# A change to a kernel

A Trainium2 kernel in raw Bass. Each change is traced through the code before it is run; then its result is given, and at the end why.

## The inputs

The reference program's inputs, by name, type and shape:

~~~text
x: float32 [128, 64, 128]
ctx_1024: float32 [128, 64, 128]
mask_BxS2_bf0: bool [128, 64]
L0_xattn_Wq: float32 [128, 1024]
L0_xattn_Wk: float32 [128, 1024]
L0_xattn_Wv: float32 [128, 1024]
L0_xattn_Wo: float32 [1024, 128]
L0_xattn_bo: float32 [128]
L0_ffn_ln_g: float32 [128]
L0_ffn_ln_b: float32 [128]
L0_ffn_rW: float32 [128, 8]
L0_ffn_rb: float32 [8]
L0_ffn_W1: float32 [8, 128, 256]
L0_ffn_b1: float32 [8, 256]
L0_ffn_W2: float32 [8, 256, 128]
L0_ffn_b2: float32 [8, 128]
~~~

## The kernel

This version passes the check below. Parts that the changes do not touch are left out, as marked.

~~~python
from contextlib import ExitStack
import concourse.bass as bass
from concourse import mybir
F32 = mybir.dt.float32
F32R = mybir.dt.float32r
BF16 = mybir.dt.bfloat16
U8 = mybir.dt.uint8
I32 = mybir.dt.int32
ALU = mybir.AluOpType
ACT = mybir.ActivationFunctionType
AX_X = mybir.AxisListType.X
P = 128
LN_EPS = 1e-5
# ... lines 14 to 16 left out
RING = 4
KEYS = [f"K{h}" for h in range(16)]
PREP = ["ZA", "ZB", "CA", "CB"]
# ... lines 20 to 34 left out
    return len(order) if who is None else sum(unit_owner(name)[who] for name in order)
class Group:
    def __init__(self, order, started, before):
        self.order, self.started, self.before = order, started, before
    def _count(self, who, n):
        if not self.started:
            return total(PREP + self.order[:n], who) if self.order is not PREP else total(self.order[:n], who)
        return total(PREP + ORDER_FIRST, who) + total(ORDER, who) * self.before + total(self.order[:n], who)
    def done(self, name, who=None):
        return self._count(who, self.order.index(name) + 1)
    def freed(self, name):
        n = self.order.index(name) - RING
        before = self.order[n] if n >= 0 else PREP[n]
# ... lines 48 to 50 left out
        return who, self._count(who, 0) - total(PREP[len(PREP) + n + 1:], who)
    def bank(self, name):
        return self.order.index(name) % RING
def xattn_ffn_kernel(nc, x, ctx_in, mask, Wq, Wk, Wv, Wo, bo, ln_g, ln_b, rW, rb, W1, b1, W2, b2, out):
    B, S, D = x.shape
    INNER = Wq.shape[1]
    DH = 64
    H = INNER // DH
    E, _, HF = W1.shape
    FC = HF // P
    NP = B * S // P
    GP = 4
    NG = NP // GP
    TG = GP * P
# ... lines 65 to 68 left out
    assert S == 64 and D == P and H == 16 and E == 8 and FC == 2 and NG == 16 and NT % 4 == 0
# ... lines 70 to 74 left out
    with ExitStack() as es:
        def sb(name, shape, dt=F32):
            return es.enter_context(nc.sbuf_tensor(name, shape, dt))
        def sem(name):
            return es.enter_context(nc.semaphore(name))
        xs = sb("xs", [P, NP, D])
        c_in = sb("c_in", [P, GP, D])
        z = sb("z", [P, GP, D])
        zT = sb("zT", [P, TG])
        cTh = sb("cTh", [P, TG], F32R)
# ... lines 85 to 94 left out
        B1, B2 = FC * D, FC * D + FC
        experts = sb("experts", [P, E, 2 * HF + B2 + D])
        upper_b = sb("upper_b", [P, P], BF16)
        ones_b = sb("ones_b", [P, P], BF16)
        ident = sb("ident", [P, P])
# ... lines 100 to 104 left out
        rb_b = sb("rb_b", [P, E])
        rW_s = sb("rW_s", [P, E])
        vec_rows = sb("vec_rows", [E * FC + 2, P])
        vec_cols = sb("vec_cols", [P, E * FC + 2])
        b1c = vec_cols[:, 0:E * FC]
        gc = vec_cols[:, E * FC:E * FC + 1]
        bc = vec_cols[:, E * FC + 1:E * FC + 2]
        bc_wide = sb("bc_wide", [P, P])
        b1_sum = sb("b1_sum", [P, E * FC])
        rW_g = sb("rW_g", [P, E])
        rb_sum = sb("rb_sum", [P, E])
        rank = sb("rank", [P, E])
        region = sb("region", [P, E])
# ... lines 118 to 121 left out
        norm = [dict(st=sb(f"st{i}", [P, GP, 6]), mv=sb(f"mv{i}", [P, GP, 2]), ve=sb(f"ve{i}", [P, GP]),
                     rs=sb(f"rs{i}", [P, GP]), nm=sb(f"nm{i}", [P, GP])) for i in range(3)]
# ... lines 124 to 129 left out
        next_slot = sb("next_slot", [P, E])
# ... lines 131 to 135 left out
        idle = sb("idle", [P, 1])
        idle_p = sb("idle_p", [P, 1])
        wq_s = kf[:, 0:2, :]
        wk_s = kf[:, 2:4, :]
        wv_s = kf[:, 4:6, :]
        wo_s = kf[:, 6:8, :].rearrange("p a (j n) -> p (a j) n", n=D)
# ... lines 142 to 145 left out
        w1_raw = vf[1][:, :, :, :].rearrange("p a j n -> p (a j n)").rearrange("p (e f) -> p e f", f=HF)
# ... lines 147 to 169 left out
        w_f = [part(B2 + D) for _ in range(DEEP)]
# ... lines 171 to 175 left out
        hid = [p[:, 8 * i:8 * i + 8, :].rearrange("p h s -> p (h s)").rearrange("p (c t) -> p c t", c=FC)
               for p in pr for i in range(2)]
        w_r = [Ah[:, 4 * i:4 * i + 4, :].rearrange("p h d -> p (h d)") for i in range(DEEP)]
        z_hi = [c[:, TILE * i:TILE * (i + 1)] for c in (cTh, cTl) for i in range(2)]
# ... lines 180 to 184 left out
        pad_ix = sb("pad_ix", [P, DEEP, TJ])
        k_tile = sb("k_tile", [P, NB_MAX])
        slots = nc.dram_tensor("slots", [REGION * E + TILE, D + 2], F32, kind="Internal").ap()
        mixed = nc.dram_tensor("mixed", [2 * B * S + DEEP * TILE, D], F32, kind="Internal").ap()
        bank = [es.enter_context(nc.psum_tensor(f"bank{i}", [P, 512], F32)) for i in range(8)]
        ring = bank[0:RING]
# ... lines 191 to 197 stand in the diff
            sem(n) for n in ("mrow_ok", "mk_ps", "mk_ok", "cq_ok", "vec_ps", "vec_ok", "w1_ok"))
        unit = sem("unit")
        act_ev = sem("act_ev")
        dve_ev = sem("dve_ev")
        c_hi = sem("c_hi")
        sc_ps = sem("sc_ps")
# ... lines 204 to 211 left out
        st_ok = sem("st_ok")
        rs_ok = sem("rs_ok")
        z_ok = sem("z_ok")
        bo_ok = sem("bo_ok")
        nl_ok, nx_ok, nz_ok = (sem(n) for n in ("nl_ok", "nx_ok", "nz_ok"))
# ... lines 217 to 226 left out
        fold_ps, fold_ok = sem("fold_ps"), sem("fold_ok")
# ... lines 228 to 239 left out
        block = es.enter_context(nc.Block())
        ROUTE = 23
        def group_of(g, first=False):
            return Group(ORDER_FIRST, False, 0) if first else Group(ORDER, True, g - 1)
        start = Group(PREP, False, 0)
        TAIL_UNIT, TAIL_ACT, TAIL_DVE = (
# ... lines 246 to 255 stand in the diff
            for e in range(E):
                sp.dma_start(experts[:, e, 2 * HF:2 * HF + FC * D].rearrange("p (c n) -> p c n", n=D),
                             W2[e].rearrange("(c p) n -> p c n", p=P)).then_inc(ld_e, 16)
            sp.wait_ge(consts, CONSTS)
            sp.dma_start(slots[E * REGION:E * REGION + TILE, :].rearrange("(j p) c -> p j c", p=P),
                         pad_rows[:, :, :]).then_inc(pad_ok, 16)
            sp.wait_ge(unit, start.done("CB"))
            sp.dma_start(xs[:, GP:2 * GP, :], x_t[:, GP:2 * GP, :]).then_inc(ld_g, 16)
            sp.dma_start(c_in[:, :, :], c_t[:, GP:2 * GP, :]).then_inc(ld_g, 16)
            sp.wait_ge(unit, group_of(0, True).done("CB"))
            sp.dma_start(xs[:, 2 * GP:3 * GP, :], x_t[:, 2 * GP:3 * GP, :]).then_inc(ld_g, 16)
            sp.dma_start(c_in[:, :, :], c_t[:, 2 * GP:3 * GP, :]).then_inc(ld_g, 16)
            with sp.Fori(3, NG) as g:
                sp.wait_ge(unit, group_of(g - 2).done("CB"))
                sp.dma_start(xs[:, bass.ds(g * GP, GP), :], x_t[:, bass.ds(g * GP, GP), :]).then_inc(ld_g, 16)
                sp.dma_start(c_in[:, :, :], c_t[:, bass.ds(g * GP, GP), :]).then_inc(ld_g, 16)
            sp.wait_ge(tab, TAB_NEXT)
            for e in range(E):
                row = sp.value_load(next_i[0:1, e:e + 1], min_val=0, max_val=REGION * E - TILE)
                sp.dma_start(slots[bass.ds(row, TILE), :].rearrange("(j p) c -> p j c", p=P),
                             pad_rows[:, :, :]).then_inc(pad_ok, 16)
            sp.wait_ge(pad_ok, 16 * (E + 1))
            sp.wait_ge(sent, 32 * GP * NG)
            sp.wait_ge(tab, TAB_ALL)
            def load_tile(s, buf):
                row = sp.value_load(tile_row_i[0:1, bass.ds(s, 1)], min_val=0, max_val=REGION * E)
                sp.dma_start(zin[buf], slots[bass.ds(row, TILE), :].rearrange("(j p) c -> p j c", p=P)).then_inc(
# ... lines 283 to 285 left out
            with sp.Fori(1, NT // DEEP) as ss:
                for buf in range(DEEP):
                    s = DEEP * ss + buf
                    sp.wait_ge(ct_ps, s - DEEP + 1)
                    sp.wait_ge(yi_st, 2 * (s - DEEP) + 2)
                    load_tile(s, buf)
            for buf in range(DEEP):
                sp.wait_ge(out_s[buf], 16 * TJ * (NT // DEEP))
            def load_y(g, buf):
                for k in range(2):
                    sp.dma_start(y_in[buf][:, k], mixed[bass.ds(k * NTOK + g * TG, TG), :].rearrange(
# ... lines 297 to 299 left out
            with sp.Fori(0, NG // 4 - 1) as gg:
                for buf in range(4):
                    g = 4 * gg + buf
                    sp.wait_ge(fin, 2 * GP * g + 2 * GP)
                    sp.dma_start(out_t[:, bass.ds(g * GP, GP), :], xs[:, bass.ds(g * GP, GP), :]).then_inc(stored, 16)
                    load_y(g + 4, buf)
            for g in range(NG - 4, NG):
                sp.wait_ge(fin, 2 * GP * g + 2 * GP)
                sp.dma_start(out_t[:, g * GP:g * GP + GP, :], xs[:, g * GP:g * GP + GP, :]).then_inc(stored, 16)
            sp.wait_ge(stored, 16 * NG)
        @block.gpsimd
        def _(pool):
            pool.memset(ident[:, :], 0.0).then_inc(consts, 1)
# ... lines 313 to 320 left out
            for e in range(E):
                pool.memset(rank[:, e:e + 1], float(E - e)).then_inc(consts, 1)
                pool.memset(region[:, e:e + 1], float(REGION * e)).then_inc(consts, 1)
# ... lines 324 to 333 left out
            pool.affine_select(out=ident[:, :], in_=ident[:, :], compare_op=ALU.not_equal, fill=1.0,
# ... lines 335 to 344 left out
            def before_scatter():
                pool.tensor_tensor(idle_p[:, :], half[:, 0:1], half[:, 0:1], ALU.mult).then_inc(idle_ok, 1)
            def prep(g):
                pool.wait_ge(st_ok, 9 * g + 9)
                pool.tensor_tensor(norm[0]["rs"][:, :], norm[0]["ve"][:, :], half[:, :], ALU.pow).then_inc(rs_ok, 1)
                pool.wait_ge(z_ok, GP * g + GP)
                pool.tensor_tensor(xs[:, bass.ds(g * GP, GP), :], xs[:, bass.ds(g * GP, GP), :],
                                   bo_b[:, :].unsqueeze(1).to_broadcast([P, GP, D]), ALU.add).then_inc(bo_ok, 1)
            def x1_deviation(r):
                pool.wait_ge(s1_ok, 9 * r + 9)
                pool.tensor_tensor(norm[1]["rs"][:, :], norm[1]["ve"][:, :], half[:, :], ALU.pow).then_inc(r1_ok, 1)
            def z2_deviation(r):
                pool.wait_ge(s2_ok, 9 * r + 9)
                pool.tensor_tensor(norm[2]["rs"][:, :], norm[2]["ve"][:, :], half[:, :], ALU.pow).then_inc(r2_ok, 1)
                pool.wait_ge(xp_ok, GP * r + GP)
                pool.tensor_tensor(xs[:, bass.ds(r * GP, GP), :], xs[:, bass.ds(r * GP, GP), :], xp[:, :, :],
                                   ALU.add).then_inc(base_ok, 1)
            def next_tokens(r):
                pool.wait_ge(sent, 32 * GP * r)
                pool.tensor_tensor(zrow[:, :, D], zrow[:, :, D], group_step[:, :], ALU.add).then_inc(tok_ok, 1)
# ... lines 365 to 376 left out
            pool.wait_ge(ld_v, 16 * 7)
# ... lines 378 to 419 left out
        def _(act):
            act.dma_start(mask_raw[:, :, :], mask.rearrange("(n two) s -> two n s", two=2)).then_inc(ld_m, 16)
            act.dma_start(vec_rows[0:E * FC, :], b1.rearrange("e (c p) -> (e c) p", p=P)).then_inc(ld_v, 16)
            act.dma_start(vec_rows[E * FC:E * FC + 1, :], ln_g.rearrange("(a d) -> a d", a=1)).then_inc(ld_v, 16)
            act.dma_start(vec_rows[E * FC + 1:E * FC + 2, :], ln_b.rearrange("(a d) -> a d", a=1)).then_inc(ld_v, 16)
            act.dma_start(bo_b[:, :], bo.rearrange("(a d) -> a d", a=1).to_broadcast([P, D])).then_inc(ld_v, 16)
# ... lines 426 to 431 stand in the diff
                               bank[k].rearrange("p (j n) -> p j n", n=P), ACT.Copy).then_inc(pro_tc, 1)
            Ap = Ah[:, :, :].rearrange("p (q two) d -> p two q d", two=2)
            for k in range(8):
                act.wait_ge(pro_m, k + 1)
                src = bank[k].rearrange("p (j n) -> p j n", n=D)
                if k < 4:
                    act.activation(Ap[:, k // 2, 4 * (k % 2):4 * (k % 2) + 4, :], src, ACT.Copy,
                                   scale=DH ** -0.5).then_inc(pro_h, 1)
# ... lines 440 to 458 stand in the diff
                    act.wait_ge(s2_ok, 9 * r)
                apply_norm(lambda t: xp[:, t, :], lambda t: xs[:, r * GP + t, :], norm[1], nx_ok, r, xp_ok)
            def z2_norm(r, rows=zrow, first=False):
                if not first:
                    act.wait_ge(sent, 32 * GP * r)
                apply_norm(lambda t: rows[:, t, 0:D], lambda t: xp[:, t, :], norm[2], nz_ok, r, zn_ok)
            def r_units(done, banks):
                for k in range(2):
                    act.wait_ge(unit, done[k])
                    act.activation(z2T[:, 256 * k:256 * k + 256], ring[banks[k]][:, 0:256],
                                   ACT.Copy).then_inc(act_ev, 1)
# ... lines 470 to 472 left out
            def t_unit(n, par, t):
# ... lines 474 to 476 left out
                act.activation(pT[:, 4 * t:4 * t + 4, :], t_ps.rearrange("p (j n) -> p j n", n=P),
                               ACT.Copy).then_inc(t_ev, 1)
# ... lines 479 to 482 left out
            def group(g, first=False, last=False):
                gr, r = group_of(g, first), g - 1
                for h, name in enumerate(KEYS):
                    if unit_owner(name)[0]:
                        act.wait_ge(unit, gr.done(name))
                        act.activation(kf[:, h, :], ring[gr.bank(name)][:, :], ACT.Copy).then_inc(act_ev, 1)
                    if not first and h in (1, 4):
                        t_unit(GP * g - 1, 1, (h - 1) // 3)
                    if not first and h == 12:
                        x1_norm(r, first=isinstance(g, int) and g == 1)
                for i in range(GP):
                    n, par = GP * g + i, i % 2
                    if not last and i == 3:
                        z_norm(g + 1)
                    for k, name in enumerate(values(i)):
                        act.wait_ge(unit, gr.done(name))
                        if k == 0 and not (first and i < 2):
                            act.wait_ge(att_ps, 2 * n - 2)
                        if first and k == 0 and i < 2:
                            act.wait_ge(w1_ok, 6)
                            act.wait_ge(mk_ps, 8)
                        par_h, q4 = k // 2, k % 2
                        for b in range(2):
                            act.activation(vf[par][64 * par_h:64 * par_h + 64, b, 4 * q4:4 * q4 + 4, :],
                                           ring[gr.bank(name)][64 * b:64 * b + 64, :].rearrange(
                                               "p (j n) -> p j n", n=D), ACT.Copy).then_inc(act_ev, 1)
                        if k == 0:
# ... lines 510 to 512 left out
                            if not first and i == 1:
                                r_units([gr.done("RA"), gr.done("RB")], [gr.bank("RA"), gr.bank("RB")])
                        if k == 1:
                            exp_half(n, par, 1)
                            if not first and i == 0:
                                z2_norm(r, first=isinstance(g, int) and g == 1)
                            if i > 0:
                                t_unit(n - 1, 1 - par, 1)
                    if not first and i == 2:
# ... lines 522 to 528 stand in the diff
            with act.Fori(2, NG - 1) as g:
                group(g)
            group(NG - 1, last=True)
            for t in range(2):
                t_unit(NP - 1, 1, t)
            x1_norm(NG - 1)
            z2_norm(NG - 1, zlast, first=True)
            r_units([TAIL_UNIT + 1, TAIL_UNIT + 2], [0, 1])
            r_exp(NG - 1)
            def hi_part(s, deep):
# ... lines 539 to 541 left out
                act.activation(z_hi[deep], bank[deep % 2][:, 0:TILE], ACT.Copy).then_inc(ch_hi, 1)
            def hidden(s, deep):
# ... lines 544 to 546 left out
                for c in range(FC):
                    act.activation(hid[deep][:, c, :], bank[2 + deep % 2][:, c * TILE:(c + 1) * TILE], ACT.Gelu,
                                   bias=w_f[deep][:, B1 + c:B1 + c + 1]).then_inc(gl_ok, 1)
# ... lines 550 to 558 left out
                    hi_part(DEEP * ss + k, k)
                    hidden(DEEP * ss + k - 1, (k - 1) % DEEP)
            hidden(NT - 1, DEEP - 1)
        @block.tensor
        def _(pe):
            def split_product(ps, lh, ll, rh, rl):
                pe.matmul(ps, lh, rh, start=True, stop=False)
# ... lines 566 to 590 stand in the diff
                    rhs = wT[rows, 0, j, :] if k < 4 else wo_s[rows, j, :]
                    last = pe.matmul(bank[k][:, q * D:(q + 1) * D], lhs, rhs, start=True, stop=True)
                last.then_inc(pro_m, 1)
            pe.wait_ge(mrow_ok, 2)
            for k in range(8):
# ... lines 596 to 602 stand in the diff
            def prep_units(gr, g, names, free=True):
                for name in names:
                    k = PREP.index(name)
                    if free:
                        ring_free(gr, name)
                    if k == 0:
                        pe.wait_ge(z_ok, GP * g + GP)
                    if k == 2:
                        pe.wait_ge(ld_g, 32 * g + 32)
                    for t in range(2):
                        tile = 2 * (k % 2) + t
                        src = z[:, tile, :] if k < 2 else c_in[:, tile, :]
                        last = pe.transpose(ring[gr.bank(name)][:, t * P:(t + 1) * P], src, ident[:, :])
                    last.then_inc(unit, 1)
            def r_transposes(r, k, ps, rows=zrow):
                pe.wait_ge(zn_ok, GP * r + GP)
                for t in range(2):
                    last = pe.transpose(ps[:, t * P:(t + 1) * P], rows[:, 2 * k + t, 0:D], ident[:, :])
                last.then_inc(unit, 1)
            def r_logits(ps):
                for t in range(GP):
                    last = pe.matmul(ps[:, t * E:(t + 1) * E], z2T[:, t * P:(t + 1) * P], rW_g[:, :],
                                     start=True, stop=True)
                last.then_inc(unit, 1)
            def r_ranks(r, ps):
# ... lines 628 to 630 left out
                for t in range(GP - 1):
                    later = GP - 1 - t
                    pe.matmul(ps[:, (t + 1) * E:GP * E].rearrange("p (t e) -> p t e", e=E), ones_b[:, :],
                              chosen_b[:, t, :].unsqueeze(1).to_broadcast([P, later, E]),
# ... lines 635 to 638 left out
                last.then_inc(unit, 1)
            def t_half(n, par, t):
# ... lines 641 to 643 left out
                for q in range(4):
                    j = 4 * t + q
                    last = pe.transpose(t_ps[:, q * P:(q + 1) * P],
                                        pr[par][:, 2 * j:2 * j + 2, :].rearrange("p a s -> p (a s)"), ident[:, :])
# ... lines 648 to 658 left out
            def scores(g, i, hf):
                n = GP * g + i
                if True:
# ... lines 662 to 664 left out
                    mrow = mask_b[:, n, :].unsqueeze(1).to_broadcast([P, 8, S])
                    pe.matmul(heads, ident_b[:, :], mrow, start=True, stop=False, skip_group_check=True)
                    for b in range(2):
                        cols = slice(i * P + 64 * b, i * P + 64 * b + 64)
                        last = pe.matmul(heads[64 * b:64 * b + 64], zT[:, cols], kf[:, 8 * hf:8 * hf + 8, cols],
                                         start=False, stop=True, skip_group_check=True)
                    last.then_inc(sc_ps, 1)
            def value_unit(gr, i, k):
# ... lines 673 to 676 left out
                split_product(ring[gr.bank(name)][:, :].rearrange("p (j n) -> p j n", n=D),
                              cTh[:, toks], cTl[:, toks], Nh[heads], Nl[heads]).then_inc(unit, 1)
            def group(g, first=False, last=False):
                gr, r = group_of(g, first), g - 1
                pe.wait_ge(dve_ev, gr._count(1, 0))
                for h, name in enumerate(KEYS):
                    ring_free(gr, name)
                    split_product(ring[gr.bank(name)][:, :], Ah[:, h, :], Al[:, h, :],
                                  cTh[:, :], cTl[:, :]).then_inc(unit, 1)
                    if not first:
                        if h == 1:
                            t_half(GP * g - 1, 1, 0)
                        if h == 4:
                            attend(GP * g - 1, 1, 0)
                            t_half(GP * g - 1, 1, 1)
                        if h == 7:
# ... lines 693 to 698 stand in the diff
                    scores(g, i, 0)
                    value_unit(gr, i, 0)
                    if i == 0:
                        pe.wait_ge(act_ev, gr.done("K15", 0))
                        pe.wait_ge(dve_ev, gr.done("K15", 1))
                    scores(g, i, 1)
# ... lines 705 to 708 left out
                    if i == 1 and not first:
                        for k, name in enumerate(("RA", "RB")):
                            ring_free(gr, name)
                            r_transposes(r, k, ring[gr.bank(name)])
                    t_half(n - 1, 1 - par, 0)
                    value_unit(gr, i, 1)
                    pe.wait_ge(act_ev, gr.done(values(i - 1)[3], 0))
                    if i < GP - 1:
                        attend(n - 1, 1 - par, 0)
                        if i == 1 and not first:
                            ring_free(gr, "RL")
                            pe.wait_ge(act_ev, gr.done("RB", 0))
                            r_logits(ring[gr.bank("RL")])
                        if i == 2 and not first:
                            ring_free(gr, "RX")
                            r_ranks(r, ring[gr.bank("RX")])
# ... lines 725 to 728 left out
                    else:
                        t_half(n - 1, 1 - par, 1)
                        value_unit(gr, i, 2)
                        value_unit(gr, i, 3)
                        if not last:
                            prep_units(gr, g + 1, PREP[:2])
                        attend(n - 1, 1 - par, 0)
# ... lines 736 to 742 stand in the diff
                group(g)
            group(NG - 1, last=True)
            for t in range(2):
                t_half(NP - 1, 1, t)
            pe.wait_ge(act_ev, TAIL_ACT)
            attend(NP - 1, 1, 0)
            attend(NP - 1, 1, 1)
            pe.wait_ge(dve_ev, TAIL_DVE)
            for k in range(2):
                r_transposes(NG - 1, k, ring[k], zlast)
            pe.wait_ge(act_ev, TAIL_ACT + 2)
            r_logits(ring[2])
            r_ranks(NG - 1, ring[3])
            def rows_t(s, deep):
# ... lines 757 to 759 left out
                for j in range(TJ):
                    last = pe.transpose(bank[deep % 2][:, j * P:(j + 1) * P], zin[deep][:, j, 0:D], ident[:, :])
                last.then_inc(ct_ps, 1)
            def up(s, deep):
                pe.wait_ge(cl_lo, s + 1)
                pe.wait_ge(wc_ok, 2 * s + 2)
                if not isinstance(s, int) or s >= 2:
                    pe.wait_ge(gl_ok, FC * (s - 1))
                for c in range(FC):
                    last = split_product(bank[2 + deep % 2][:, c * TILE:(c + 1) * TILE],
                                         w_r[deep][:, c * P:(c + 1) * P], w_r[deep][:, HF + c * P:HF + (c + 1) * P],
                                         z_hi[deep], z_lo[deep])
                last.then_inc(up_ps, 1)
            def down(s, deep):
                pe.wait_ge(gl_ok, FC * (s + 1))
                if not isinstance(s, int) or s >= 2:
                    pe.wait_ge(yv_ok, s - 1)
                for j in range(TJ):
                    for c in range(FC):
                        last = pe.matmul(bank[4 + deep % 2][:, j * D:(j + 1) * D],
                                         hid[deep][:, c, j * P:(j + 1) * P], w_f[deep][:, c * D:(c + 1) * D],
                                         start=(c == 0), stop=(c == FC - 1))
# ... lines 782 to 790 left out
                for k in range(DEEP):
                    rows_t(DEEP * ss + k, k)
                    up(DEEP * ss + k - 1, (k - 1) % DEEP)
                    down(DEEP * ss + k - 2, (k - 2) % DEEP)
            up(NT - 1, DEEP - 1)
            down(NT - 2, DEEP - 2)
# ... lines 797 to 817 stand in the diff
                dve.tensor_copy(experts[:, :, 0:HF].bitcast(F32R), w1_raw).then_inc(w1_ok, 1)
# ... lines 819 to 824 stand in the diff
                                  ALU.mult).then_inc(mrow_ok, 1)
            dve.wait_ge(consts, CONSTS)
            for b in range(2):
                dve.tensor_copy(causal_q[64 * b:64 * b + 64, :],
                                causal[64 * b:64 * b + 64, 64 * b:64 * b + 64]).then_inc(cq_ok, 1)
            Ahp = Ah[:, :, :].rearrange("p (q two) d -> p two q d", two=2)
            Alp = Al[:, :, :].rearrange("p (q two) d -> p two q d", two=2)
            for k in range(8):
                dve.wait_ge(pro_h, k + 1)
                src = bank[k].rearrange("p (j n) -> p j n", n=D)
                js = slice(4 * (k % 2), 4 * (k % 2) + 4)
                if k < 4:
                    dve.scalar_tensor_tensor(out=Alp[:, k // 2, js, :], in0=src, scalar=DH ** -0.5,
                                             in1=Ahp[:, k // 2, js, :].bitcast(F32), op0=ALU.mult,
                                             op1=ALU.subtract).then_inc(pro_l, 1)
# ... lines 840 to 866 stand in the diff
                    dve.tensor_tensor(cTl[:, 256 * k:256 * k + 256], ring[gr.bank(name)][:, 0:256],
                                      cTh[:, 256 * k:256 * k + 256].bitcast(F32), ALU.subtract).then_inc(dve_ev, 1)
            def add_attention(n):
                dve.wait_ge(att_ps, 2 * n + 2)
                dve.tensor_tensor(xs[:, n, :], o_ps[:, 0:D], xs[:, n, :], ALU.add).then_inc(att_ok, 1)
            def shift_half(n, par, t):
                hs = slice(8 * t, 8 * t + 8)
                src = s_ps[t][:, :].rearrange("p (h s) -> p h s", s=S)
                dve.wait_ge(sc_ps, 2 * n + t + 1)
                dve.reduce_max(mx[:, par, hs], src, AX_X).then_inc(sm_st, 1)
                dve.wait_ge(sm_st, 6 * n + t + 1)
                dve.tensor_tensor(pr[par][:, hs, :], src, mx[:, par, hs].unsqueeze(2).to_broadcast([P, 8, S]),
                                  ALU.subtract).then_inc(shifted, 1)
            def normalize_half(n, par, t):
# ... lines 881 to 886 left out
                dve.tensor_tensor(pr[par][:, hs, :], pr[par][:, hs, :],
                                  ri[:, par, hs].unsqueeze(2).to_broadcast([P, 8, S]), ALU.mult).then_inc(probs, 1)
            wide_ranks = rank[:, :].unsqueeze(1).to_broadcast([P, GP, E])
            def wide(a):
                return a.unsqueeze(2).to_broadcast([P, GP, E])
# ... lines 892 to 898 left out
            def route_a(r, ps, ready, freed, rows=zrow, first=False):
                ch = Chain(r, 0)
                dve.wait_ge(unit, ready)
                dve.tensor_tensor(rt[:, 2], ps[:, 0:GP * E].rearrange("p (t e) -> p t e", e=E),
                                  rb_sum[:, :].unsqueeze(1).to_broadcast([P, GP, E]), ALU.add).then_inc(dve_ev, 1)
# ... lines 904 to 907 left out
                ch.step(dve.scalar_tensor_tensor(out=rt[:, 3], in0=rt[:, 0], scalar=0.0, in1=wide_ranks,
                                                 op0=ALU.is_equal, op1=ALU.mult))
                if not first:
# ... lines 911 to 913 left out
                ch.step(dve.scalar_tensor_tensor(out=rt[:, 5], in0=rt[:, 4], scalar=-1e30, in1=rt[:, 0],
                                                 op0=ALU.mult, op1=ALU.add))
                ch.step(dve.reduce_max(rq[:, 2], rt[:, 5], AX_X))
                ch.step(dve.tensor_tensor(rt[:, 6], rt[:, 5], wide(rq[:, 2]), ALU.is_equal))
                ch.step(dve.tensor_tensor(rt[:, 6], rt[:, 6], wide_ranks, ALU.mult))
                ch.step(dve.reduce_max(rq[:, 3], rt[:, 6], AX_X))
                ch.step(dve.tensor_tensor(rt[:, 5], wide_ranks, wide(rq[:, 3]), ALU.is_equal))
                dve.tensor_tensor(chosen_b[:, :, :], rt[:, 4], rt[:, 5], ALU.add).then_inc(ch_ok, 1)
                assert ch.at == 10
            def route_b(r):
# ... lines 924 to 927 left out
                ch.step(dve.tensor_tensor(rt[:, 7], rt[:, 1], chosen_b[:, :, :], ALU.mult))
                ch.step(dve.reduce_sum(rq[:, 5], rt[:, 7], AX_X))
                ch.step(dve.scalar_tensor_tensor(out=rq[:, 6], in0=rq[:, 4], scalar=1e-8, in1=rq[:, 5],
                                                 op0=ALU.mult, op1=ALU.max))
                ch.step(dve.reciprocal(rq[:, 7], rq[:, 6]))
                ch.step(dve.tensor_tensor(rt[:, 7], rt[:, 7], wide(rq[:, 7]), ALU.mult))
                for k in range(2):
                    dve.tensor_tensor(rt[:, 8 if k else 6], rt[:, 7], rt[:, 4 + k], ALU.mult).then_inc(rt_ok, 1)
# ... lines 936 to 942 left out
            def route_c(r, ps, ready, ix=slot_ix):
                ch = Chain(r, 10)
                dve.wait_ge(unit, ready)
                ch.step(dve.tensor_tensor(rt[:, 2], ps[:, 0:GP * E].rearrange("p (t e) -> p t e", e=E),
                                          next_slot[:, :].unsqueeze(1).to_broadcast([P, GP, E]), ALU.add))
                dve.tensor_tensor(next_slot[:, :], ps[:, GP * E:GP * E + E], next_slot[:, :],
                                  ALU.add).then_inc(dve_ev, 1)
                for k in range(2):
                    dve.tensor_tensor(rt[:, 8 + k], rt[:, 2], rt[:, 4 + k], ALU.mult).then_inc(rt_ok, 1)
# ... lines 952 to 958 left out
            def group(g, first=False, last=False):
                gr, r = group_of(g, first), g - 1
                if not first:
                    add_attention(GP * g - 2)
                for h, name in enumerate(KEYS):
                    if unit_owner(name)[1]:
                        dve.wait_ge(unit, gr.done(name))
                        dve.tensor_copy(kf[:, h, :], ring[gr.bank(name)][:, :]).then_inc(dve_ev, 1)
                    if not first:
                        if h == 3 and not (isinstance(g, int) and g == 1):
                            route_b(g - 2)
                        if h == 7:
                            add_attention(GP * g - 1)
                            dve.wait_ge(att_ok, GP * g)
                            norm_stats(lambda t: xs[:, r * GP + t, :], norm[1], s1_ok, r)
                        if h == 11:
                            norm_shift(norm[1], r1_ok, r, nx_ok)
                        if h == 15:
                            dve.wait_ge(xp_ok, GP * r + GP)
                            norm_stats(lambda t: xp[:, t, :], norm[2], s2_ok, r)
                for i in range(GP):
                    n, par = GP * g + i, i % 2
                    if not (first and i < 2):
# ... lines 982 to 984 left out
                    if i == 0:
                        dve.wait_ge(bo_ok, g + 1)
                        if not first:
                            norm_shift(norm[2], r2_ok, r, nz_ok)
                    elif i > 1:
                        add_attention(n - 2)
                    if not last and i == 1:
                        prep_stats(g + 1)
                    normalize_half(n, par, 0)
                    normalize_half(n, par, 1)
                    if not last and i == 1:
                        norm_shift(norm[0], rs_ok, g + 1, nl_ok)
                    if i == 1 and not first:
                        route_a(r, ring[gr.bank("RL")], gr.done("RL"), gr.done("RL", 1),
                                first=isinstance(g, int) and g == 1)
                    if i == 2 and not first:
# ... lines 1001 to 1009 stand in the diff
            with dve.Fori(2, NG - 1) as g:
                group(g)
            group(NG - 1, last=True)
            add_attention(NP - 2)
            add_attention(NP - 1)
            dve.wait_ge(att_ok, NP)
            norm_stats(lambda t: xs[:, (NG - 1) * GP + t, :], norm[1], s1_ok, NG - 1)
            norm_shift(norm[1], r1_ok, NG - 1, nx_ok)
            route_b(NG - 2)
            dve.wait_ge(xp_ok, GP * NG)
            norm_stats(lambda t: xp[:, t, :], norm[2], s2_ok, NG - 1)
            norm_shift(norm[2], r2_ok, NG - 1, nz_ok)
            route_a(NG - 1, ring[2], TAIL_UNIT + 3, TAIL_DVE + 1, zlast, first=True)
            route_c(NG - 1, ring[3], TAIL_UNIT + 4, slot_ix_last)
# ... lines 1024 to 1029 left out
            step(dve.tensor_copy(next_i[:, :], next_slot[:, :]))
            assert count[0] == TAB_NEXT
            step(dve.tensor_tensor(n_tok, next_slot[:, :], region[:, :], ALU.subtract))
            step(dve.tensor_tensor(reg_cmp, n_tok.unsqueeze(2).to_broadcast([P, E, NB_MAX]),
                                   k_tile[:, :].unsqueeze(1).to_broadcast([P, E, NB_MAX]), ALU.is_gt))
            step(dve.reduce_sum(n_tile, reg_cmp, AX_X))
            step(dve.tensor_tensor(tri, rank[:, :].unsqueeze(1).to_broadcast([P, E, E]),
                                   rank[:, :].unsqueeze(2).to_broadcast([P, E, E]), ALU.is_ge))
            step(dve.tensor_tensor(tri_n, tri, n_tile.unsqueeze(1).to_broadcast([P, E, E]), ALU.mult))
            step(dve.reduce_sum(tile_end, tri_n, AX_X))
            dve.wait_ge(tn_ok, 1)
            step(dve.tensor_tensor(tile_cmp, tile_no.unsqueeze(2).to_broadcast([P, NT, E]),
                                   tile_end.unsqueeze(1).to_broadcast([P, NT, E]), ALU.is_ge))
            step(dve.reduce_sum(tile_e, tile_cmp, AX_X))
            step(dve.tensor_tensor(tile_cnt, tile_cmp, n_tile.unsqueeze(1).to_broadcast([P, NT, E]), ALU.mult))
            step(dve.reduce_sum(tile_st, tile_cnt, AX_X))
            step(dve.tensor_scalar(tile_live, tile_e, float(E), float(TILE), ALU.is_lt, ALU.mult))
            step(dve.tensor_tensor(tile_st, tile_no, tile_st, ALU.subtract))
            step(dve.tensor_tensor(tile_st, tile_st, tile_live, ALU.mult))
            step(dve.scalar_tensor_tensor(out=tile_row, in0=tile_e, scalar=float(REGION), in1=tile_st,
                                          op0=ALU.mult, op1=ALU.add))
            step(dve.tensor_copy(tile_row_i[:, :], tile_row))
            step(dve.tensor_scalar(tile_code, tile_e, -1.0, float(E), ALU.mult, ALU.add))
# ... lines 1053 to 1056 left out
            def weights(s, deep):
                e = dve.value_load(tile_e_i[0:1, bass.ds(s, 1)], min_val=0, max_val=E - 1)
                src = experts[:, bass.ds(e, 1), :].rearrange("p a c -> p (a c)")
# ... lines 1060 to 1062 left out
                dve.tensor_copy(w_r[deep], src[:, 0:2 * HF]).then_inc(wc_ok, 1)
                dve.tensor_copy(w_f[deep], src[:, 2 * HF:]).then_inc(wc_ok, 1)
# ... lines 1065 to 1070 left out
            def destinations(s, deep):
                dve.wait_ge(zi[deep], 4 * (s - deep) + 16)
                dve.tensor_scalar(ix_f[deep][:, 0, :], zin[deep][:, :, D + 1], tile_code[:, bass.ds(s, 1)],
                                  float(-NTOK), ALU.is_equal, ALU.mult).then_inc(yi_st, 1)
                dve.wait_ge(yi_st, 2 * s + 1)
                dve.scalar_tensor_tensor(out=ix_f[deep][:, 1, :], in0=ix_f[deep][:, 0, :], scalar=float(NTOK),
                                         in1=zin[deep][:, :, D], op0=ALU.add, op1=ALU.add).then_inc(yi_st, 1)
            def results(s, deep):
# ... lines 1079 to 1081 left out
                dve.tensor_tensor(y_sb[deep], bank[4 + deep % 2][:, 0:TJ * D].rearrange("p (j d) -> p j d", d=D),
                                  w_f[deep][:, B2:].unsqueeze(1).to_broadcast([P, TJ, D]), ALU.add).then_inc(yv_ok, 1)
# ... lines 1084 to 1099 left out
            def add_experts(g, buf):
                dve.wait_ge(yl[buf], 8 * (g - buf) + 32)
                for k in range(2):
                    if k == 1:
                        dve.wait_ge(fin, 2 * GP * g + GP)
                    for t in range(GP):
                        dve.scalar_tensor_tensor(
                            out=xs[:, g * GP + t, :], in0=y_in[buf][:, k, t, :],
                            scalar=wgt[:, k, bass.ds(g * GP + t, 1)], in1=xs[:, g * GP + t, :],
                            op0=ALU.mult, op1=ALU.add).then_inc(fin, 1)
# ... lines 1110 to 1116 left out
def kernel(**inputs):
# ... lines 1118 to 1127 left out
    for i, (shape, dtype) in enumerate(_OUTS):
# ... lines 1129 to 1134 left out
~~~

## The check

Each version is built for the chip and then run in the instruction-level simulator with its race detector on. The run must end, and the outputs must be finite and agree with the reference within bounds. A version can fail by a data race, a semaphore race, a deadlock, NaN or inf, wrong values, a read of memory that it has not written, or a refusal by the build. The simulator fills memory that was never written with NaN and refuses most reads of bytes that still belong to an earlier tile. The race detector takes semaphore waits and drains, with what follows from them, as order. Queue order serves between TensorE's matmuls and transposes, except in the row-tile case below; on another engine it does not order a compute instruction's write after an earlier compute instruction's read, whatever the distance. It also counts as data races, when nothing orders them, two engines on one PSUM bank and 32-partition quadrant, reads included; two matmuls from different row tiles of one tiling mode into one bank and quadrant; and two Pool instructions in which different Q7 cores both read or both write the same 16 partitions, the cores being counted from each operand's start partition. A wait on an engine's compute instruction covers its earlier compute instructions. Most reads of SBUF or PSUM bytes last written under another tensor's name are refused, padding included.

## Change 1, to the kernel above

~~~diff
--- before.py
+++ after.py
@@ -191,7 +191,8 @@
         s_ps = bank[4:6]
         t_ps = bank[6]
         o_ps = bank[7]
-        ld_w, ld_c, ld_m, ld_v, ld_e, ld_g = (sem(n) for n in ("ld_w", "ld_c", "ld_m", "ld_v", "ld_e", "ld_g"))
+        ld_w = [sem(f"ld_w{i}") for i in range(4)]
+        ld_m, ld_v, ld_e, ld_g = (sem(n) for n in ("ld_m", "ld_v", "ld_e", "ld_g"))
         consts, pro_t, pro_tc, pro_m, pro_h, pro_l = (
             sem(n) for n in ("consts", "pro_t", "pro_tc", "pro_m", "pro_h", "pro_l"))
         mrow_ok, mk_ps, mk_ok, cq_ok, vec_ps, vec_ok, w1_ok = (
@@ -246,10 +247,10 @@
             total(PREP + ORDER_FIRST, who) + total(ORDER, who) * (NG - 1) - total(PREP, who) for who in (None, 0, 1))
         @block.sync
         def _(sp):
-            sp.dma_start(wq_s, Wq.rearrange("d (a n) -> d a n", a=2)).then_inc(ld_w, 16)
-            sp.dma_start(wk_s, Wk.rearrange("d (a n) -> d a n", a=2)).then_inc(ld_w, 16)
-            sp.dma_start(wv_s, Wv.rearrange("d (a n) -> d a n", a=2)).then_inc(ld_w, 16)
-            sp.dma_start(wo_s, Wo.rearrange("(j p) n -> p j n", p=P)).then_inc(ld_w, 16)
+            sp.dma_start(wq_s, Wq.rearrange("d (a n) -> d a n", a=2)).then_inc(ld_w[0], 16)
+            sp.dma_start(wk_s, Wk.rearrange("d (a n) -> d a n", a=2)).then_inc(ld_w[1], 16)
+            sp.dma_start(wv_s, Wv.rearrange("d (a n) -> d a n", a=2)).then_inc(ld_w[2], 16)
+            sp.dma_start(wo_s, Wo.rearrange("(j p) n -> p j n", p=P)).then_inc(ld_w[3], 16)
             sp.dma_start(xs[:, 0:GP, :], x_t[:, 0:GP, :]).then_inc(ld_g, 16)
             sp.dma_start(c_in[:, :, :], c_t[:, 0:GP, :]).then_inc(ld_g, 16)
             sp.dma_start(w1_raw, W1.rearrange("e d f -> d e f")).then_inc(ld_e, 16)
@@ -426,6 +427,19 @@
             act.dma_start(rb_b[:, :], rb.rearrange("(a d) -> a d", a=1).to_broadcast([P, E])).then_inc(ld_v, 16)
             act.dma_start(rW_s[:, :], rW).then_inc(ld_v, 16)
             act.dma_start(experts[:, :, 2 * HF + B2:], b2.rearrange("(a e) d -> a e d", a=1).to_broadcast([P, E, D])).then_inc(ld_v, 16)
+            def prep_units(gr):
+                for k, name in enumerate(PREP):
+                    act.wait_ge(unit, gr.done(name))
+                    dst = zT if k < 2 else cTh
+                    act.activation(dst[:, 256 * (k % 2):256 * (k % 2) + 256], ring[gr.bank(name)][:, 0:256],
+                                   ACT.Copy).then_inc(act_ev, 1)
+            def apply_norm(dst, src, m, ready, n, done):
+                act.wait_ge(ready, n + 1)
+                for t in range(GP):
+                    act.activation(dst(t), src(t), ACT.Identity, bias=m["nm"][:, t:t + 1],
+                                   scale=m["rs"][:, t:t + 1]).then_inc(done, 1)
+            def z_norm(g):
+                apply_norm(lambda t: z[:, t, :], lambda t: xs[:, g * GP + t, :], norm[0], nl_ok, g, z_ok)
             for k in range(3):
                 act.wait_ge(pro_t, k + 1)
                 act.activation(wT[:, k // 2, 4 * (k % 2):4 * (k % 2) + 4, :],
@@ -440,19 +454,8 @@
                 else:
                     act.activation(Nh[:, (k - 4) // 2, 4 * (k % 2):4 * (k % 2) + 4, :], src,
                                    ACT.Copy).then_inc(pro_h, 1)
-            def prep_units(gr):
-                for k, name in enumerate(PREP):
-                    act.wait_ge(unit, gr.done(name))
-                    dst = zT if k < 2 else cTh
-                    act.activation(dst[:, 256 * (k % 2):256 * (k % 2) + 256], ring[gr.bank(name)][:, 0:256],
-                                   ACT.Copy).then_inc(act_ev, 1)
-            def apply_norm(dst, src, m, ready, n, done):
-                act.wait_ge(ready, n + 1)
-                for t in range(GP):
-                    act.activation(dst(t), src(t), ACT.Identity, bias=m["nm"][:, t:t + 1],
-                                   scale=m["rs"][:, t:t + 1]).then_inc(done, 1)
-            def z_norm(g):
-                apply_norm(lambda t: z[:, t, :], lambda t: xs[:, g * GP + t, :], norm[0], nl_ok, g, z_ok)
+                if k == 4:
+                    z_norm(0)
             def x1_norm(r, first=False):
                 if not first:
                     act.wait_ge(base_ok, r)
@@ -522,7 +525,6 @@
                         r_exp(r)
                 if not last:
                     prep_units(gr)
-            z_norm(0)
             prep_units(start)
             group(0, first=True)
             group(1)
@@ -566,25 +568,23 @@
                 pe.matmul(ps, lh, rl, start=False, stop=False)
                 return pe.matmul(ps, ll, rh, start=False, stop=True)
             pe.wait_ge(consts, CONSTS)
-            pe.wait_ge(ld_w, 64)
             for k in range(6):
                 w = (wq_s, wk_s, wv_s)[k // 2]
+                pe.wait_ge(ld_w[k // 2], 16)
                 for j in range(4):
                     last = pe.transpose(bank[k][:, j * P:(j + 1) * P], w[:, k % 2, j * P:(j + 1) * P], ident[:, :])
                 last.then_inc(pro_t, 1)
-            pe.wait_ge(ld_v, 16 * 7)
-            pe.transpose(bank[7][:, 0:E * FC + 2], vec_rows[:, :], ident[0:E * FC + 2, 0:E * FC + 2]).then_inc(vec_ps, 1)
             pe.wait_ge(pro_tc, 6)
-            pe.wait_ge(vec_ok, 2)
-            pe.wait_ge(ld_e, 16 * (E + 1))
-            for u in range(E * FC):
-                pe.matmul(bank[6][:, u:u + 1], w1_raw[:, u // FC, (u % FC) * P:(u % FC + 1) * P], bc,
-                          start=True, stop=True)
-            pe.matmul(bank[6][:, 32:32 + E], bc_wide[:, :], rW_s[:, :], start=True, stop=True).then_inc(fold_ps, 1)
-            pe.wait_ge(fold_ok, 1)
+            pe.wait_ge(ld_w[3], 16)
             for k in range(8):
                 hp, q4 = (k // 2) % 2, k % 2
                 rows = slice(64 * hp, 64 * hp + 64)
+                if k == 4:
+                    pe.wait_ge(ld_v, 16 * 7)
+                    pe.transpose(bank[7][:, 0:E * FC + 2], vec_rows[:, :],
+                                 ident[0:E * FC + 2, 0:E * FC + 2]).then_inc(vec_ps, 1)
+                if k == 7:
+                    pe.wait_ge(vec_ok, 1)
                 for q in range(4):
                     j = 4 * q4 + q
                     lhs = wT[rows, 1, j, :] if k < 4 else wT[rows, 2, j, :]
@@ -596,7 +596,6 @@
                 pe.wait_ge(pro_l, k + 1)
                 pe.matmul(bank[k][:, :].rearrange("p (n s) -> p n s", s=S), sel2[:, :],
                           mask_row[:, 8 * k:8 * k + 8, :], start=True, stop=True).then_inc(mk_ps, 1)
-            pe.wait_ge(mk_ok, 8)
             def ring_free(gr, name):
                 who, value = gr.freed(name)
                 pe.wait_ge(dve_ev if who else act_ev, value)
@@ -693,6 +692,8 @@
                             attend(GP * g - 1, 1, 1)
                 for i in range(GP):
                     n, par = GP * g + i, i % 2
+                    if first and i == 0:
+                        pe.wait_ge(fold_ok, 1)
                     if i == 0:
                         pe.wait_ge(act_ev, gr.done("K7", 0))
                         pe.wait_ge(dve_ev, gr.done("K7", 1))
@@ -736,7 +737,15 @@
                         if not last:
                             prep_units(gr, g + 1, PREP[2:])
                         attend(n - 1, 1 - par, 1)
+            pe.wait_ge(mk_ok, 4)
             prep_units(start, 0, PREP, free=False)
+            pe.wait_ge(mk_ok, 8)
+            pe.wait_ge(vec_ok, 2)
+            pe.wait_ge(ld_e, 16 * (E + 1))
+            for u in range(E * FC):
+                pe.matmul(bank[6][:, u:u + 1], w1_raw[:, u // FC, (u % FC) * P:(u % FC + 1) * P], bc,
+                          start=True, stop=True)
+            pe.matmul(bank[6][:, 32:32 + E], bc_wide[:, :], rW_s[:, :], start=True, stop=True).then_inc(fold_ps, 1)
             group(0, first=True)
             group(1)
             with pe.Fori(2, NG - 1) as g:
@@ -797,21 +806,26 @@
             down(NT - 1, DEEP - 1)
         @block.vector
         def _(dve):
+            def norm_stats(src, m, done, g):
+                for t in range(GP):
+                    dve.bn_stats(m["st"][:, t, :], src(t)).then_inc(done, 1)
+                dve.wait_ge(done, 9 * g + 4)
+                dve.memset(idle[:, :], 0.0)
+                for t in range(GP):
+                    dve.bn_aggr(m["mv"][:, t, :], m["st"][:, t, :]).then_inc(done, 1)
+                dve.wait_ge(done, 9 * g + 8)
+                dve.tensor_scalar(m["ve"][:, :], m["mv"][:, :, 1], LN_EPS, None, ALU.add).then_inc(done, 1)
+            def norm_shift(m, ready, g, done):
+                dve.wait_ge(ready, g + 1)
+                dve.scalar_tensor_tensor(out=m["nm"][:, :], in0=m["mv"][:, :, 0], scalar=-1.0, in1=m["rs"][:, :],
+                                         op0=ALU.mult, op1=ALU.mult).then_inc(done, 1)
+            def prep_stats(g):
+                dve.wait_ge(ld_g, 32 * g + 32)
+                norm_stats(lambda t: xs[:, g * GP + t, :], norm[0], st_ok, g)
             for k in range(3, 6):
                 dve.wait_ge(pro_t, k + 1)
                 dve.tensor_copy(wT[:, k // 2, 4 * (k % 2):4 * (k % 2) + 4, :],
                                 bank[k].rearrange("p (j n) -> p j n", n=P)).then_inc(pro_tc, 1)
-            dve.wait_ge(vec_ps, 1)
-            dve.tensor_copy(vec_cols[:, :], bank[7][:, 0:E * FC + 2]).then_inc(vec_ok, 1)
-            dve.wait_ge(vec_ok, 1)
-            dve.tensor_copy(bc_wide[:, :], bc.to_broadcast([P, P])).then_inc(vec_ok, 1)
-            dve.wait_ge(fold_ps, 1)
-            b1_out = experts[:, :, 2 * HF + B1:2 * HF + B2]
-            dve.tensor_tensor(b1_out, bank[6][:, 0:E * FC].rearrange("p (e c) -> p e c", c=FC),
-                              b1c.rearrange("p (e c) -> p e c", c=FC), ALU.add).then_inc(w1_ok, 1)
-            dve.tensor_tensor(rb_sum[:, :], bank[6][:, 32:32 + E], rb_b[:, :], ALU.add).then_inc(fold_ok, 1)
-            dve.tensor_scalar(rW_g[:, :], rW_s[:, :], gc, None, ALU.mult).then_inc(w1_ok, 1)
-            dve.tensor_copy(next_slot[:, :], region[:, :]).then_inc(w1_ok, 1)
             def split_w1():
                 dve.tensor_scalar(w1_raw, w1_raw, gc, None, ALU.mult).then_inc(w1_ok, 1)
                 dve.wait_ge(w1_ok, 4)
@@ -819,6 +833,7 @@
                 dve.wait_ge(w1_ok, 5)
                 dve.tensor_tensor(experts[:, :, HF:2 * HF].bitcast(F32R), w1_raw, experts[:, :, 0:HF],
                                   ALU.subtract).then_inc(w1_ok, 1)
+            prep_stats(0)
             dve.wait_ge(ld_m, 16)
             for k in range(2):
                 dve.tensor_scalar(mask_row[:, 32 * k:32 * k + 32, :], mask_raw[:, 32 * k:32 * k + 32, :], NEG, None,
@@ -840,27 +855,18 @@
                 else:
                     dve.tensor_tensor(Nl[:, (k - 4) // 2, js, :], src, Nh[:, (k - 4) // 2, js, :].bitcast(F32),
                                       ALU.subtract).then_inc(pro_l, 1)
+                if k == 3:
+                    dve.wait_ge(vec_ps, 1)
+                    dve.tensor_copy(vec_cols[:, :], bank[7][:, 0:E * FC + 2]).then_inc(vec_ok, 1)
+                    dve.wait_ge(vec_ok, 1)
+                    dve.tensor_copy(bc_wide[:, :], bc.to_broadcast([P, P])).then_inc(vec_ok, 1)
+                if k == 1:
+                    norm_shift(norm[0], rs_ok, 0, nl_ok)
             dve.wait_ge(cq_ok, 2)
             for k in range(8):
                 dve.wait_ge(mk_ps, k + 1)
                 dve.tensor_tensor(mask_b[:, 8 * k:8 * k + 8, :], bank[k].rearrange("p (n s) -> p n s", s=S),
                                   causal_q[:, :].unsqueeze(1).to_broadcast([P, 8, S]), ALU.min).then_inc(mk_ok, 1)
-            def norm_stats(src, m, done, g):
-                for t in range(GP):
-                    dve.bn_stats(m["st"][:, t, :], src(t)).then_inc(done, 1)
-                dve.wait_ge(done, 9 * g + 4)
-                dve.memset(idle[:, :], 0.0)
-                for t in range(GP):
-                    dve.bn_aggr(m["mv"][:, t, :], m["st"][:, t, :]).then_inc(done, 1)
-                dve.wait_ge(done, 9 * g + 8)
-                dve.tensor_scalar(m["ve"][:, :], m["mv"][:, :, 1], LN_EPS, None, ALU.add).then_inc(done, 1)
-            def norm_shift(m, ready, g, done):
-                dve.wait_ge(ready, g + 1)
-                dve.scalar_tensor_tensor(out=m["nm"][:, :], in0=m["mv"][:, :, 0], scalar=-1.0, in1=m["rs"][:, :],
-                                         op0=ALU.mult, op1=ALU.mult).then_inc(done, 1)
-            def prep_stats(g):
-                dve.wait_ge(ld_g, 32 * g + 32)
-                norm_stats(lambda t: xs[:, g * GP + t, :], norm[0], st_ok, g)
             def prep_units(gr):
                 for k, name in enumerate(("CA", "CB")):
                     dve.wait_ge(act_ev, gr.done(name, 0))
@@ -1001,9 +1007,14 @@
                         route_c(r, ring[gr.bank("RX")], gr.done("RX"))
                 if not last:
                     prep_units(gr)
-            prep_stats(0)
-            norm_shift(norm[0], rs_ok, 0, nl_ok)
             prep_units(start)
+            dve.wait_ge(fold_ps, 1)
+            b1_out = experts[:, :, 2 * HF + B1:2 * HF + B2]
+            dve.tensor_tensor(b1_out, bank[6][:, 0:E * FC].rearrange("p (e c) -> p e c", c=FC),
+                              b1c.rearrange("p (e c) -> p e c", c=FC), ALU.add).then_inc(w1_ok, 1)
+            dve.tensor_tensor(rb_sum[:, :], bank[6][:, 32:32 + E], rb_b[:, :], ALU.add).then_inc(fold_ok, 1)
+            dve.tensor_scalar(rW_g[:, :], rW_s[:, :], gc, None, ALU.mult).then_inc(w1_ok, 1)
+            dve.tensor_copy(next_slot[:, :], region[:, :]).then_inc(w1_ok, 1)
             split_w1()
             group(0, first=True)
             group(1)
~~~

### Trace

1. The hunks in order.
 - Semaphores: `ld_w` becomes four semaphores, and `ld_w` and `ld_c` leave the name list.
 - sync: each weight load increments its own `ld_w[i]`.
 - scalar: `prep_units`, `apply_norm` and `z_norm` are defined earlier. `z_norm(0)` moves into the prologue loop after `k == 4` (buffers `z`, `xs`, `norm[0]`; semaphores `nl_ok`, `z_ok`).
 - tensor: weight waits are per `k // 2`. The `vec_rows` transpose into bank 7 moves to `k == 4`, with `vec_ok >= 1` at `k == 7`. The fold into bank 6 moves behind `prep_units(start)`. `mk_ok` is waited at 4 and then at 8. `fold_ok` is waited at `i == 0` of the first group.
 - vector: the norm helpers are defined earlier. `prep_stats(0)` moves before the mask rows, `norm_shift` after `k == 1`, the vec copies after `k == 3`, and the fold readers after `prep_units(start)`.

2. Weight loads. `pe.wait_ge(ld_w[k // 2], 16)` has k=0,1 on semaphore 0, k=2,3 on 1, and k=4,5 on 2, matching `(wq_s, wk_s, wv_s)[k // 2]`. Each semaphore has one DMA and the wait takes the full 16. The Trainium skill's page on DMA says only the full 16 means that all data landed, and that DMAs sharing a semaphore can fill each other's count. Separate semaphores are what make partial waiting sound. `wo_s` is read only for k >= 4, after `pe.wait_ge(ld_w[3], 16)`. `ld_c` has no printed user.

3. Bank 7 in the prologue. The six transposes use banks 0 to 5, and `pro_tc >= 6` clears them. Products k=0..3 use banks 0..3. At k=4, PE waits `ld_v` 112 and transposes into bank 7, incrementing `vec_ps`. Could product 7 overwrite it, or meet it from another row tile (rows 0:18 against 64:128)? `pe.wait_ge(vec_ok, 1)` at k=7 follows the DVE copy, which waited for `vec_ps`, so the transpose is complete and has been read. Both concerns close there.

4. Cycle test on that wait. DVE reaches its k=3 step with `pro_h` 4, which needs `pro_m` 4, and PE gives that before the transpose. DVE then waits `vec_ps` 1. PE issues it after `ld_v` only, with no DVE wait between. PE at k=7 needs `vec_ok` 1, issued directly after. Products 4, 5 and 6 need no DVE progress. No cycle.

5. Early statistics. `prep_stats(0)` waits `ld_g` 32, the first `xs` and `c_in` loads, and no third `ld_g` load is issued until `start.done("CB")`. That unit follows PE's wait on `z_ok` 4, hence these statistics, and PE's own `ld_g` 32 wait. So 32 cannot be made up of later increments.
 Pool's pow reads `half`, a constant, after `st_ok` 9. DVE's `consts` wait now comes after `prep_stats(0)`. Is the constant still ordered? DVE waited `pro_t` up to 6 first, and PE did `pe.wait_ge(consts, CONSTS)` before any transpose. The order carries through.

6. The normalization chain: `st_ok` 9, Pool's `rs_ok` 1, DVE `norm_shift` after k=1, `nl_ok` 1, ACT `z_norm(0)` after k=4, `z_ok` 4. DVE needs `pro_h` 2 to reach the shift, and ACT delivers that without `nl_ok`. ACT stops after `pro_h` 5, while DVE needs only 2 to release it. `mv` is covered by the wait at `9 * g + 8`. ACT's `rs` pointer, written by Pool, is covered because DVE waited `rs_ok` before `nl_ok`. Pool's bias add into `xs` waits `z_ok` 4, after both readers of group 0.
 Pool's statements around its call of `prep(0)` are left out. The printed wait before them is `pool.wait_ge(ld_v, 16 * 7)`, which depends only on DMAs.

7. Mask stage. DVE writes `mask_row` after the statistics, and `mrow_ok` 2 still gates PE. Mask matmul k waits `pro_l` k+1, so the bank's product has been consumed. `pe.wait_ge(mk_ok, 4)` releases banks 0..3, and the start units ZA, ZB, CA, CB sit at indices 0..3, hence exactly those banks. DVE may still read banks 4..7, and the start units touch none of them. Mask increments come from one engine in order, so 4 is unambiguous.

8. Could `zT`, `cTh` or `cTl` now be written while a prologue view is live? ACT writes `zT` and `cTh` after `unit` increments, which follow every mask matmul and product on PE, and DVE writes `cTl` after waiting on `act_ev` for ACT's copies. Only `z`, `norm[0]` and the `xs` bias add move into the product loop. `z` is declared under its own name, 512 elements per partition; the view definitions for `wT` and the mask rows are left out, so nothing more is claimed about those. The group 1 loads also follow the CB unit, so only the fold still needs prologue inputs: `w1_raw` in `vf[1]`, `bc`, `bc_wide`, `rW_s`. None is a destination of those loads.

9. Fold. PE waits `mk_ok` 8, so bank 6's mask read is done; `vec_ok` 2, so `bc` and `bc_wide` exist; and all nine `ld_e` loads at 144. `rW_s` is covered by the earlier `ld_v` wait. PE writes columns 0..15 and 32..39 with `start=True`, and DVE reads exactly those columns. Each is a single-matmul group, so cleared written-bits harm no open sum.
 DVE reads bank 6 after `fold_ps`. The second read increments `fold_ok`, and a wait on it covers the earlier `b1_out` read too. Does PE touch bank 6 before that wait? In the first group's key loop every `t_half` is under `if not first`, and keys use ring banks 0..3. The `fold_ok` wait is at `i == 0`, before any `t_half`.

10. Fold against the first group. DVE's `prep_units(start)` needs `act_ev` for CA and CB; ACT needs the start units, already issued by PE before the fold. DVE then waits `fold_ps`, which PE issues before `group(0)`. Keys owned by DVE wait behind fold and split, but nothing in those waits for a key. No cycle.

11. `w1_ok` still counts b1, `rW_g`, `next_slot` as 1..3 and the split as 4..6. The in-place scaling of `w1_raw` follows `fold_ps`, so PE has finished reading. ACT's first writes of `vf` wait `w1_ok` 6. `rW_g` is written after the `fold_ok` increment; PE first reads it in group 1, after `pe.wait_ge(dve_ev, gr._count(1, 0))`, whose increments come later on DVE. `gc` and `b1c` are behind DVE's own `vec_ok` 1 wait, and `rb_b` is behind `vec_ps` through PE's `ld_v` wait.

12. Removed waits. The old `mk_ok` 8 before the start units also protected banks 4..7, and it now stands before the fold, still ahead of `group(0)`. `mask_b` is therefore complete before `scores`. Helpers moved upward are defined before use on every engine. Operands keep their engines and memories; no new SBUF or PSUM tensor appears.

13. Weighing. No fault follows from the printed lines. The riskiest new access is the delayed fold in bank 6, closed by `mk_ok` 8 before it and `fold_ok` 1 before `t_half`. Next is the vec transpose in bank 7, closed by `vec_ok` 1 at k=7. Remaining doubt lies in the left-out Pool order and view definitions. The forecast is that the version passes.

Verdict before the run: it passes the check (chance of passing: 88 in 100).

### Result

The version passed the check.

## Why change 1 passed

A near version failed with a data race:

~~~text
PsumBankConflict: PSUM bank conflict (core 0): PE WRITE(bank7) and the earlier DVE READ(bank7) both use PSUM bank 7, partitions 0-31, and nothing orders them: the earlier instruction is DVE instruction #4 and engine PE is only synchronized with DVE instructions through #3.
Prior Instruction I-3599 : DVE TensorCopy wait:S[vec_ps]>=1 out=[dt.float32@vec_cols_set:[[18, 128], [1, 18]]] in=[dt.float32@bank7_set:[[512, 128], [1, 18]]]  update:S[vec_ok]++1
[cut]
~~~

From that version to this one:

~~~diff
--- before.py
+++ after.py
@@ -575,6 +575,4 @@
                     last = pe.transpose(bank[k][:, j * P:(j + 1) * P], w[:, k % 2, j * P:(j + 1) * P], ident[:, :])
                 last.then_inc(pro_t, 1)
-            pe.wait_ge(ld_v, 16 * 7)
-            pe.transpose(bank[7][:, 0:E * FC + 2], vec_rows[:, :], ident[0:E * FC + 2, 0:E * FC + 2]).then_inc(vec_ps, 1)
             pe.wait_ge(pro_tc, 6)
             pe.wait_ge(ld_w[3], 16)
@@ -582,4 +580,10 @@
                 hp, q4 = (k // 2) % 2, k % 2
                 rows = slice(64 * hp, 64 * hp + 64)
+                if k == 4:
+                    pe.wait_ge(ld_v, 16 * 7)
+                    pe.transpose(bank[7][:, 0:E * FC + 2], vec_rows[:, :],
+                                 ident[0:E * FC + 2, 0:E * FC + 2]).then_inc(vec_ps, 1)
+                if k == 7:
+                    pe.wait_ge(vec_ok, 1)
                 for q in range(4):
                     j = 4 * q4 + q
@@ -823,8 +827,4 @@
                 dve.tensor_copy(wT[:, k // 2, 4 * (k % 2):4 * (k % 2) + 4, :],
                                 bank[k].rearrange("p (j n) -> p j n", n=P)).then_inc(pro_tc, 1)
-            dve.wait_ge(vec_ps, 1)
-            dve.tensor_copy(vec_cols[:, :], bank[7][:, 0:E * FC + 2]).then_inc(vec_ok, 1)
-            dve.wait_ge(vec_ok, 1)
-            dve.tensor_copy(bc_wide[:, :], bc.to_broadcast([P, P])).then_inc(vec_ok, 1)
             def split_w1():
                 dve.tensor_scalar(w1_raw, w1_raw, gc, None, ALU.mult).then_inc(w1_ok, 1)
@@ -856,4 +856,9 @@
                     dve.tensor_tensor(Nl[:, (k - 4) // 2, js, :], src, Nh[:, (k - 4) // 2, js, :].bitcast(F32),
                                       ALU.subtract).then_inc(pro_l, 1)
+                if k == 3:
+                    dve.wait_ge(vec_ps, 1)
+                    dve.tensor_copy(vec_cols[:, :], bank[7][:, 0:E * FC + 2]).then_inc(vec_ok, 1)
+                    dve.wait_ge(vec_ok, 1)
+                    dve.tensor_copy(bc_wide[:, :], bc.to_broadcast([P, P])).then_inc(vec_ok, 1)
                 if k == 1:
                     norm_shift(norm[0], rs_ok, 0, nl_ok)
~~~

The place most easily broken is bank 7. DVE's `tensor_copy(vec_cols[:, :], bank[7][:, 0:E * FC + 2])` reads the bank that product k=7 then overwrites. In the kernel before the change, `pe.wait_ge(vec_ok, 2)` stood ahead of the fold and so ahead of all products. Change 1 moves that wait behind `prep_units(start)`. The new `pe.wait_ge(vec_ok, 1)` at `k == 7` takes its place: the first `vec_ok` increment is made by that very copy.

The near version has the transpose and copy early but no `vec_ok` wait before the products. PE's last wait on DVE there is `pe.wait_ge(pro_tc, 6)`, which covers DVE's three `wT` copies. This fits the message: PE is synchronized through #3, and the vec copy is #4. The PE instruction is cut from the message; product 7 is the likely writer, as the first later PE write to bank 7.

The message gives the rule: two engines on one PSUM bank and partition group need an order. The Trainium skill's page on PSUM states it per bank and quadrant and says the hardware does not arbitrate.

The moved wait makes no cycle. At k=4 PE adds only a DMA wait before the transpose. DVE's `k == 3` step needs `pro_h` 4 and, ahead of that, its load, constant and `rs_ok` 1 waits; none of these waits on product 7 in the printed lines.

The trace in hindsight. The forecast was right. Step 3 decided it, by closing product 7 against the bank 7 copy with `pe.wait_ge(vec_ok, 1)`; step 4 ruled out the cycle, and step 12 accounts for the moved `mk_ok` wait. Step 8 is false in "only the fold still needs prologue inputs": `split_w1()` also reads `w1_raw` and `gc`, and the `rW_g` scaling reads `rW_s` and `gc`. Step 11 covers the `w1_raw` and `gc` reads, and the `rW_s` read is behind DVE's `vec_ps` wait through PE's `ld_v` wait; the later `xs` and `c_in` loads do not target them. Step 8 is also false in "Only `z`, `norm[0]` and the `xs` bias add move into the product loop": the DVE writes of `vec_cols` and `bc_wide` move there too, after `k == 3`. Both tensors are declared under their own names, and `vec_ok` orders their readers. Step 6 left Pool's placement of `prep(0)` open, and step 8 left the view definitions open, both on left-out lines. The pass settles both for the simulator; a chip was not run.

To carry over. When a PSUM evacuation and the wait behind it are moved among products that reuse the bank, find the first later TensorE write to that bank and check that a wait ahead of it covers the evacuating instruction itself, not only earlier ones on that engine.
